# Division of the Gram-matrix unloading between ScalarE and VectorE, with a new placement for the last tile's late products

A Trainium2 kernel in raw Bass, reviewed for correctness before it was run.

## The reference

~~~python
import numpy as np
import jax
import jax.numpy as jnp
def _softmax(x, axis=-1):
    return jax.nn.softmax(x, axis=axis)
def _gelu(x):
    return jax.nn.gelu(x, approximate=True)
def _silu(x):
    return jax.nn.silu(x)
def _sigmoid(x):
    return jax.nn.sigmoid(x)
def _layernorm(x, axis=-1, eps=1e-05):
    m = jnp.mean(x, axis=axis, keepdims=True)
    v = jnp.var(x, axis=axis, keepdims=True)
    return (x - m) / jnp.sqrt(v + eps)
def _scatter_add(tgt, idx, src, axis=0):
    return tgt.at[idx].add(src)
def _segment_sum(src, seg, n):
    return jax.ops.segment_sum(src, seg, n)
kernel_name = 'mk_dlrm_tower_d1_rec_r8_f0e18f'
def setup_inputs(seed: int=0):
    np.random.seed(seed)
    _w = jnp.asarray
    def _rec_inputs():
        import jax
        import jax.numpy as jnp
        _tk = jax.random.key(seed)
        dense_ctx = jax.random.normal(jax.random.fold_in(_tk, 190), (512, 16), jnp.float32)
        ids = jnp.stack([jax.random.randint(jax.random.fold_in(_tk, 200 + f), (512,), 0, v, jnp.int32) for f, v in enumerate([1250, 125000, 125000, 125000, 12500, 125000, 1000, 1250, 125000, 1000, 1000, 125000, 1250, 1250, 1250, 125000, 1000, 1000, 12500, 125000, 125000, 1250, 1250, 12500, 1250, 12500, 1000, 1000, 1000, 1250, 1250, 125000, 1250, 1250, 12500, 12500, 125000, 125000, 1250, 1000, 125000, 12500, 1000, 12500, 1000, 125000, 12500, 1250, 1250, 12500])], axis=1)
        tbl_0 = 0.05 * jax.random.normal(jax.random.fold_in(_tk, 500 + 0), (1250, 16), jnp.float32)
        tbl_1 = 0.05 * jax.random.normal(jax.random.fold_in(_tk, 500 + 1), (125000, 16), jnp.float32)
        tbl_2 = 0.05 * jax.random.normal(jax.random.fold_in(_tk, 500 + 2), (125000, 16), jnp.float32)
        tbl_3 = 0.05 * jax.random.normal(jax.random.fold_in(_tk, 500 + 3), (125000, 16), jnp.float32)
        tbl_4 = 0.05 * jax.random.normal(jax.random.fold_in(_tk, 500 + 4), (12500, 16), jnp.float32)
        tbl_5 = 0.05 * jax.random.normal(jax.random.fold_in(_tk, 500 + 5), (125000, 16), jnp.float32)
        tbl_6 = 0.05 * jax.random.normal(jax.random.fold_in(_tk, 500 + 6), (1000, 16), jnp.float32)
        tbl_7 = 0.05 * jax.random.normal(jax.random.fold_in(_tk, 500 + 7), (1250, 16), jnp.float32)
        tbl_8 = 0.05 * jax.random.normal(jax.random.fold_in(_tk, 500 + 8), (125000, 16), jnp.float32)
        tbl_9 = 0.05 * jax.random.normal(jax.random.fold_in(_tk, 500 + 9), (1000, 16), jnp.float32)
        tbl_10 = 0.05 * jax.random.normal(jax.random.fold_in(_tk, 500 + 10), (1000, 16), jnp.float32)
        tbl_11 = 0.05 * jax.random.normal(jax.random.fold_in(_tk, 500 + 11), (125000, 16), jnp.float32)
        tbl_12 = 0.05 * jax.random.normal(jax.random.fold_in(_tk, 500 + 12), (1250, 16), jnp.float32)
        tbl_13 = 0.05 * jax.random.normal(jax.random.fold_in(_tk, 500 + 13), (1250, 16), jnp.float32)
        tbl_14 = 0.05 * jax.random.normal(jax.random.fold_in(_tk, 500 + 14), (1250, 16), jnp.float32)
        tbl_15 = 0.05 * jax.random.normal(jax.random.fold_in(_tk, 500 + 15), (125000, 16), jnp.float32)
        tbl_16 = 0.05 * jax.random.normal(jax.random.fold_in(_tk, 500 + 16), (1000, 16), jnp.float32)
        tbl_17 = 0.05 * jax.random.normal(jax.random.fold_in(_tk, 500 + 17), (1000, 16), jnp.float32)
        tbl_18 = 0.05 * jax.random.normal(jax.random.fold_in(_tk, 500 + 18), (12500, 16), jnp.float32)
        tbl_19 = 0.05 * jax.random.normal(jax.random.fold_in(_tk, 500 + 19), (125000, 16), jnp.float32)
        tbl_20 = 0.05 * jax.random.normal(jax.random.fold_in(_tk, 500 + 20), (125000, 16), jnp.float32)
        tbl_21 = 0.05 * jax.random.normal(jax.random.fold_in(_tk, 500 + 21), (1250, 16), jnp.float32)
        tbl_22 = 0.05 * jax.random.normal(jax.random.fold_in(_tk, 500 + 22), (1250, 16), jnp.float32)
        tbl_23 = 0.05 * jax.random.normal(jax.random.fold_in(_tk, 500 + 23), (12500, 16), jnp.float32)
        tbl_24 = 0.05 * jax.random.normal(jax.random.fold_in(_tk, 500 + 24), (1250, 16), jnp.float32)
        tbl_25 = 0.05 * jax.random.normal(jax.random.fold_in(_tk, 500 + 25), (12500, 16), jnp.float32)
        tbl_26 = 0.05 * jax.random.normal(jax.random.fold_in(_tk, 500 + 26), (1000, 16), jnp.float32)
        tbl_27 = 0.05 * jax.random.normal(jax.random.fold_in(_tk, 500 + 27), (1000, 16), jnp.float32)
        tbl_28 = 0.05 * jax.random.normal(jax.random.fold_in(_tk, 500 + 28), (1000, 16), jnp.float32)
        tbl_29 = 0.05 * jax.random.normal(jax.random.fold_in(_tk, 500 + 29), (1250, 16), jnp.float32)
        tbl_30 = 0.05 * jax.random.normal(jax.random.fold_in(_tk, 500 + 30), (1250, 16), jnp.float32)
        tbl_31 = 0.05 * jax.random.normal(jax.random.fold_in(_tk, 500 + 31), (125000, 16), jnp.float32)
        tbl_32 = 0.05 * jax.random.normal(jax.random.fold_in(_tk, 500 + 32), (1250, 16), jnp.float32)
        tbl_33 = 0.05 * jax.random.normal(jax.random.fold_in(_tk, 500 + 33), (1250, 16), jnp.float32)
        tbl_34 = 0.05 * jax.random.normal(jax.random.fold_in(_tk, 500 + 34), (12500, 16), jnp.float32)
        tbl_35 = 0.05 * jax.random.normal(jax.random.fold_in(_tk, 500 + 35), (12500, 16), jnp.float32)
        tbl_36 = 0.05 * jax.random.normal(jax.random.fold_in(_tk, 500 + 36), (125000, 16), jnp.float32)
        tbl_37 = 0.05 * jax.random.normal(jax.random.fold_in(_tk, 500 + 37), (125000, 16), jnp.float32)
        tbl_38 = 0.05 * jax.random.normal(jax.random.fold_in(_tk, 500 + 38), (1250, 16), jnp.float32)
        tbl_39 = 0.05 * jax.random.normal(jax.random.fold_in(_tk, 500 + 39), (1000, 16), jnp.float32)
        tbl_40 = 0.05 * jax.random.normal(jax.random.fold_in(_tk, 500 + 40), (125000, 16), jnp.float32)
        tbl_41 = 0.05 * jax.random.normal(jax.random.fold_in(_tk, 500 + 41), (12500, 16), jnp.float32)
        tbl_42 = 0.05 * jax.random.normal(jax.random.fold_in(_tk, 500 + 42), (1000, 16), jnp.float32)
        tbl_43 = 0.05 * jax.random.normal(jax.random.fold_in(_tk, 500 + 43), (12500, 16), jnp.float32)
        tbl_44 = 0.05 * jax.random.normal(jax.random.fold_in(_tk, 500 + 44), (1000, 16), jnp.float32)
        tbl_45 = 0.05 * jax.random.normal(jax.random.fold_in(_tk, 500 + 45), (125000, 16), jnp.float32)
        tbl_46 = 0.05 * jax.random.normal(jax.random.fold_in(_tk, 500 + 46), (12500, 16), jnp.float32)
        tbl_47 = 0.05 * jax.random.normal(jax.random.fold_in(_tk, 500 + 47), (1250, 16), jnp.float32)
        tbl_48 = 0.05 * jax.random.normal(jax.random.fold_in(_tk, 500 + 48), (1250, 16), jnp.float32)
        tbl_49 = 0.05 * jax.random.normal(jax.random.fold_in(_tk, 500 + 49), (12500, 16), jnp.float32)
        _rk = jax.random.fold_in(_tk, 7)
        W_top1 = 0.0283866 * jax.random.normal(jax.random.fold_in(_tk, 801), (1241, 512), jnp.float32)
        W_top2 = 0.0441942 * jax.random.normal(jax.random.fold_in(_tk, 802), (512, 256), jnp.float32)
        W_top3 = 0.0625 * jax.random.normal(jax.random.fold_in(_tk, 803), (256, 1), jnp.float32)
        b_top1 = jnp.zeros((512,), jnp.float32)
        b_top2 = jnp.zeros((256,), jnp.float32)
        return (dense_ctx, ids, tbl_0, tbl_1, tbl_2, tbl_3, tbl_4, tbl_5, tbl_6, tbl_7, tbl_8, tbl_9, tbl_10, tbl_11, tbl_12, tbl_13, tbl_14, tbl_15, tbl_16, tbl_17, tbl_18, tbl_19, tbl_20, tbl_21, tbl_22, tbl_23, tbl_24, tbl_25, tbl_26, tbl_27, tbl_28, tbl_29, tbl_30, tbl_31, tbl_32, tbl_33, tbl_34, tbl_35, tbl_36, tbl_37, tbl_38, tbl_39, tbl_40, tbl_41, tbl_42, tbl_43, tbl_44, tbl_45, tbl_46, tbl_47, tbl_48, tbl_49, W_top1, b_top1, W_top2, b_top2, W_top3)
    dense_ctx, ids, tbl_0, tbl_1, tbl_2, tbl_3, tbl_4, tbl_5, tbl_6, tbl_7, tbl_8, tbl_9, tbl_10, tbl_11, tbl_12, tbl_13, tbl_14, tbl_15, tbl_16, tbl_17, tbl_18, tbl_19, tbl_20, tbl_21, tbl_22, tbl_23, tbl_24, tbl_25, tbl_26, tbl_27, tbl_28, tbl_29, tbl_30, tbl_31, tbl_32, tbl_33, tbl_34, tbl_35, tbl_36, tbl_37, tbl_38, tbl_39, tbl_40, tbl_41, tbl_42, tbl_43, tbl_44, tbl_45, tbl_46, tbl_47, tbl_48, tbl_49, W_top1, b_top1, W_top2, b_top2, W_top3 = _rec_inputs()
    def _L0_rec_setup():
        import jax, jax.numpy as jnp
        import numpy as np
        _NUM_FIELDS = 50
        _I_IDX, _J_IDX = np.triu_indices(_NUM_FIELDS, k=1)
        key = jax.random.key(seed)
        x = jax.random.normal(key, (2048, _NUM_FIELDS, 16), dtype=jnp.float32)
        return {'x': x}
    _L0_rec_all = _L0_rec_setup()
    _L0_rec_in = {k: v for k, v in _L0_rec_all.items() if k in ()}
    del _L0_rec_all
    return {'dense_ctx': dense_ctx, 'ids': ids, 'tbl_0': tbl_0, 'tbl_1': tbl_1, 'tbl_2': tbl_2, 'tbl_3': tbl_3, 'tbl_4': tbl_4, 'tbl_5': tbl_5, 'tbl_6': tbl_6, 'tbl_7': tbl_7, 'tbl_8': tbl_8, 'tbl_9': tbl_9, 'tbl_10': tbl_10, 'tbl_11': tbl_11, 'tbl_12': tbl_12, 'tbl_13': tbl_13, 'tbl_14': tbl_14, 'tbl_15': tbl_15, 'tbl_16': tbl_16, 'tbl_17': tbl_17, 'tbl_18': tbl_18, 'tbl_19': tbl_19, 'tbl_20': tbl_20, 'tbl_21': tbl_21, 'tbl_22': tbl_22, 'tbl_23': tbl_23, 'tbl_24': tbl_24, 'tbl_25': tbl_25, 'tbl_26': tbl_26, 'tbl_27': tbl_27, 'tbl_28': tbl_28, 'tbl_29': tbl_29, 'tbl_30': tbl_30, 'tbl_31': tbl_31, 'tbl_32': tbl_32, 'tbl_33': tbl_33, 'tbl_34': tbl_34, 'tbl_35': tbl_35, 'tbl_36': tbl_36, 'tbl_37': tbl_37, 'tbl_38': tbl_38, 'tbl_39': tbl_39, 'tbl_40': tbl_40, 'tbl_41': tbl_41, 'tbl_42': tbl_42, 'tbl_43': tbl_43, 'tbl_44': tbl_44, 'tbl_45': tbl_45, 'tbl_46': tbl_46, 'tbl_47': tbl_47, 'tbl_48': tbl_48, 'tbl_49': tbl_49, 'W_top1': W_top1, 'b_top1': b_top1, 'W_top2': W_top2, 'b_top2': b_top2, 'W_top3': W_top3}
def reference(dense_ctx, ids, tbl_0, tbl_1, tbl_2, tbl_3, tbl_4, tbl_5, tbl_6, tbl_7, tbl_8, tbl_9, tbl_10, tbl_11, tbl_12, tbl_13, tbl_14, tbl_15, tbl_16, tbl_17, tbl_18, tbl_19, tbl_20, tbl_21, tbl_22, tbl_23, tbl_24, tbl_25, tbl_26, tbl_27, tbl_28, tbl_29, tbl_30, tbl_31, tbl_32, tbl_33, tbl_34, tbl_35, tbl_36, tbl_37, tbl_38, tbl_39, tbl_40, tbl_41, tbl_42, tbl_43, tbl_44, tbl_45, tbl_46, tbl_47, tbl_48, tbl_49, W_top1, b_top1, W_top2, b_top2, W_top3):
    import jax
    import jax.numpy as jnp
    def _L0_rec_ref(x):
        import jax, jax.numpy as jnp
        import numpy as np
        _NUM_FIELDS = 50
        _I_IDX, _J_IDX = np.triu_indices(_NUM_FIELDS, k=1)
        gram = jnp.einsum('bid,bjd->bij', x, x)
        return gram[:, _I_IDX, _J_IDX]
    e = jnp.stack([tbl_0[ids[:, 0]], tbl_1[ids[:, 1]], tbl_2[ids[:, 2]], tbl_3[ids[:, 3]], tbl_4[ids[:, 4]], tbl_5[ids[:, 5]], tbl_6[ids[:, 6]], tbl_7[ids[:, 7]], tbl_8[ids[:, 8]], tbl_9[ids[:, 9]], tbl_10[ids[:, 10]], tbl_11[ids[:, 11]], tbl_12[ids[:, 12]], tbl_13[ids[:, 13]], tbl_14[ids[:, 14]], tbl_15[ids[:, 15]], tbl_16[ids[:, 16]], tbl_17[ids[:, 17]], tbl_18[ids[:, 18]], tbl_19[ids[:, 19]], tbl_20[ids[:, 20]], tbl_21[ids[:, 21]], tbl_22[ids[:, 22]], tbl_23[ids[:, 23]], tbl_24[ids[:, 24]], tbl_25[ids[:, 25]], tbl_26[ids[:, 26]], tbl_27[ids[:, 27]], tbl_28[ids[:, 28]], tbl_29[ids[:, 29]], tbl_30[ids[:, 30]], tbl_31[ids[:, 31]], tbl_32[ids[:, 32]], tbl_33[ids[:, 33]], tbl_34[ids[:, 34]], tbl_35[ids[:, 35]], tbl_36[ids[:, 36]], tbl_37[ids[:, 37]], tbl_38[ids[:, 38]], tbl_39[ids[:, 39]], tbl_40[ids[:, 40]], tbl_41[ids[:, 41]], tbl_42[ids[:, 42]], tbl_43[ids[:, 43]], tbl_44[ids[:, 44]], tbl_45[ids[:, 45]], tbl_46[ids[:, 46]], tbl_47[ids[:, 47]], tbl_48[ids[:, 48]], tbl_49[ids[:, 49]]], axis=1)
    z = _L0_rec_ref(e)
    z = z.reshape(z.shape[0], -1)
    h = jnp.concatenate([z, dense_ctx], axis=1)
    h = jnp.maximum(h @ W_top1 + b_top1, 0.0)
    h = jnp.maximum(h @ W_top2 + b_top2, 0.0)
    y = h @ W_top3
    return y
_drawn_inputs = setup_inputs
def setup_inputs(seed=0):
    import zlib
    import numpy as np
    out = dict(_drawn_inputs(seed))
    spreads = {'b_top1': (0.0, 0.1), 'b_top2': (0.0, 0.1)}
    factors = {'tbl_0': 5.47,
     'tbl_1': 4.897,
     'tbl_2': 4.37,
     'tbl_3': 4.44,
     'tbl_4': 4.58,
     'tbl_5': 4.837,
     'tbl_6': 4.315,
     'tbl_7': 4.59,
     'tbl_8': 4.895,
     'tbl_9': 4.638,
     'tbl_10': 4.604,
     'tbl_11': 4.541,
     'tbl_12': 4.307,
     'tbl_13': 4.873,
     'tbl_14': 4.717,
     'tbl_15': 4.489,
     'tbl_16': 4.89,
     'tbl_17': 4.095,
     'tbl_18': 4.721,
     'tbl_19': 5.069,
     'tbl_20': 4.494,
     'tbl_21': 4.711,
     'tbl_22': 4.774,
     'tbl_23': 5.031,
     'tbl_24': 4.527,
     'tbl_25': 4.565,
     'tbl_26': 4.634,
     'tbl_27': 5.207,
     'tbl_28': 4.58,
     'tbl_29': 4.836,
     'tbl_30': 4.932,
     'tbl_31': 5.642,
     'tbl_32': 5.038,
     'tbl_33': 4.625,
     'tbl_34': 5.383,
     'tbl_35': 4.492,
     'tbl_36': 4.617,
     'tbl_37': 4.506,
     'tbl_38': 4.659,
     'tbl_39': 4.278,
     'tbl_40': 4.789,
     'tbl_41': 5.145,
     'tbl_42': 4.726,
     'tbl_43': 4.671,
     'tbl_44': 4.854,
     'tbl_45': 4.564,
     'tbl_46': 4.642,
     'tbl_47': 4.179,
     'tbl_48': 4.746,
     'tbl_49': 4.822}
    for name, (base, spread) in spreads.items():
        noise = np.random.default_rng([zlib.crc32(name.encode()), seed]).standard_normal(out[name].shape)
        drawn = base * np.exp(spread * noise) if base else spread * noise
        out[name] = jnp.asarray(drawn.astype(out[name].dtype))
    for name, factor in factors.items():
        out[name] = (out[name] * factor).astype(out[name].dtype)
    return out
~~~

## The kernel before

This version failed with a data race:

~~~text
PsumBankConflict: PSUM bank conflict (core 0): Activation READ(gram) and the earlier DVE READ(gram) both use PSUM bank 0, partitions 64-95, and nothing orders them: the earlier instruction is DVE instruction #79 and engine Activation is only synchronized with DVE instructions through #73. Two engines may not access one 2048-byte PSUM bank within the same 32-partition quadrant at the same time, reads included and whether or not their bytes overlap (here partitions 64-126 on DVE and 64-126 on Activation): the bank is one single-ported RAM per partition and the hardware does not arbitrate. On trn2 the NEFF runs to completion and NRT reports TRAINIUM_NC_ERROR_TYPE_PSUM_COLLISION (NRT_EXEC_COMPLETED_WITH_ERR, code 1004), a colliding read can return corrupted data and a colliding Activation or DVE write is mostly dropped; measured for every pairing of a PE write, an Activation read or write and a DVE read or write in one block, clean across quadrants and across banks. Order the two with a semaphore wait, or put them on different banks. (neuron-cc's scheduler fences such pairs, in a pass concourse does not run; Tile serializes the accesses to each PSUM bank.)
Prior Instruction I-762 : DVE TensorCopy wait:S[y_made]>=1 out=[dt.float32@z_set+393216:[[6144, 63], [1, 128], [128, 6]]] in=[dt.float32@gram_set+131074:[[2048, 63], [512, 4], [13, 32], [2, 6]]]  update:S[y_copied1]++1
[cut]
~~~

~~~python
import itertools
from contextlib import ExitStack
import numpy as np
import concourse.bass as bass
from concourse import mybir
P = 128
B = 512
TILES = B // P
F = 50
D = 16
W = 2 * D
ROWS = [1250, 125000, 125000, 125000, 12500, 125000, 1000, 1250, 125000, 1000, 1000, 125000, 1250,
        1250, 1250, 125000, 1000, 1000, 12500, 125000, 125000, 1250, 1250, 12500, 1250, 12500, 1000,
        1000, 1000, 1250, 1250, 125000, 1250, 1250, 12500, 12500, 125000, 125000, 1250, 1000, 125000,
        12500, 1000, 12500, 1000, 125000, 12500, 1250, 1250, 12500]
R = 10
SMALL = [f for f in range(F) if ROWS[f] <= R * P]
LARGE = [f for f in range(F) if ROWS[f] > R * P]
SLOTS = SMALL + LARGE
NS = len(SMALL)
NL = len(LARGE)
H1 = 512
H2 = 256
Q = 4
QP = P // Q
SIDE = 64
CH = 12
GC = CH + 1
XS = 1
YS = XS + CH
MS = YS + CH
HALF = NL // 2
UPPER = NS - 1
MID = UPPER + NS
LATE = MID + CH
COLS = LATE + CH - 1
WIDE = SIDE - 1
XB = COLS - WIDE
XA = CH // 2
AHEAD = 4
BC = 4
SC = 3
NBC = -(-NS // BC)
NSC = -(-NS // SC)
ROUND = 1.5 * 2 ** 23
TABLE_PARTS = [(0, SC), (SC, 3 * SC), (3 * SC, 6 * SC), (6 * SC, NS)]
def field_groups(size):
    return [(a, min(a + size, NS)) for a in range(0, NS, size)]
def build_tower(nc, ids, ids_t, extra, small, w1, w2, b2, w3, ident_in, iota_in, out, *tables):
    f32 = mybir.dt.float32
    bf16 = mybir.dt.bfloat16
    i32 = mybir.dt.int32
    ALU = mybir.AluOpType
    ACT = mybir.ActivationFunctionType
    AX = mybir.AxisListType
    ctx = ExitStack()
    with ctx:
        def sb(name, shape, dt=f32):
            return ctx.enter_context(nc.sbuf_tensor(name, shape, dt))
        def ps(name, shape):
            return ctx.enter_context(nc.psum_tensor(name, shape, f32))
        def sem(name):
            return ctx.enter_context(nc.semaphore(name))
        ids_sb = sb("ids_sb", [P, TILES, F], i32)
        ids_t_sb = sb("ids_t_sb", [NS, B], i32)
        ident = sb("ident", [P, P])
        iota = sb("iota", [P, 3 + R])
        table = sb("table", [P, NS, R * D])
        w1_sb = sb("w1_sb", [P, CH, H1])
        w2_sb = sb("w2_sb", [P, H1 // P, H2])
        b2_sb = sb("b2_sb", [1, H2])
        w3_sb = sb("w3_sb", [P, H2])
        ident_bf = sb("ident_bf", [P, P], bf16)
        quot_f = sb("quot_f", [NS, B])
        quot_t = sb("quot_t", [P, B], bf16)
        quot = sb("quot", [P, TILES, NS])
        rem = sb("rem", [P, TILES, NS])
        mask = sb("mask", [P, TILES, NS, R])
        onehot = sb("onehot", [P, 2, NS, P])
        square = sb("square", [P, BC * P])
        picked = sb("picked", [P, 3, SC, D, R])
        fixed = sb("fixed", [P, 2, 2 * NS - 1, W])
        moving = sb("moving", [P, TILES, MS, W])
        scols = sb("scols", [P, 2, QP, COLS])
        mcols = sb("mcols", [P, 2, QP, MS])
        z = sb("z", [P, TILES, CH, P])
        ones = sb("ones", [1, P])
        h1 = sb("h1", [P, H1])
        h1t = sb("h1t", [P, H1 // P, P])
        h2w = sb("h2w", [P, H2])
        y = sb("y", [P, TILES])
        gram = ps("gram", [P, Q, 512])
        p1 = ps("p1", [P, H1])
        pt = ps("pt", [P, BC * P])
        psm = ps("psm", [P, 2, 512])
        ids_loaded = sem("ids_loaded")
        ids_t_loaded = sem("ids_t_loaded")
        consts_loaded = sem("consts_loaded")
        tables_loaded = [sem(f"tables_loaded{n}") for n in range(len(TABLE_PARTS))]
        w1_loaded = sem("w1_loaded")
        w2_loaded = sem("w2_loaded")
        extra_loaded = sem("extra_loaded")
        mid_gathered = [sem(f"mid_gathered{t}") for t in range(TILES)]
        late_gathered = [sem(f"late_gathered{t}") for t in range(TILES)]
        last_gathered = sem("last_gathered")
        selector_ready = sem("selector_ready")
        quot_ready = sem("quot_ready")
        ones_ready = sem("ones_ready")
        bcast_made = sem("bcast_made")
        bcast_used = sem("bcast_used")
        onehot_ready = sem("onehot_ready")
        rows_made = sem("rows_made")
        rows_used = sem("rows_used")
        folded = sem("folded")
        padded = sem("padded")
        smalls_placed = sem("smalls_placed")
        small_cols = sem("small_cols")
        mid_cols = sem("mid_cols")
        late_cols = sem("late_cols")
        mid_upper = sem("mid_upper")
        late_upper = sem("late_upper")
        last_upper = sem("last_upper")
        y_made = sem("y_made")
        x_made = sem("x_made")
        xa_made = sem("xa_made")
        y_copied = [sem(f"y_copied{h}") for h in range(2)]
        x_copied = [sem(f"x_copied{h}") for h in range(2)]
        xa_copied = sem("xa_copied")
        pair_copied = sem("pair_copied")
        sums_made = sem("sums_made")
        h1_ready = sem("h1_ready")
        h1t_made = sem("h1t_made")
        h1t_ready = sem("h1t_ready")
        p2_made = sem("p2_made")
        y_ready = sem("y_ready")
        stored = sem("stored")
        dve_step = sem("dve_step")
        block = ctx.enter_context(nc.Block())
        top_mask = iota[:, 2 + R:3 + R]
        def gram_part(base, h, a, b):
            g = gram[base:base + WIDE, :, 0:QP * GC].rearrange("p q (j c) -> p q j c", c=GC)
            return g[:, :, :, 1 + a:1 + b].rearrange("p q j (k h) -> p q j k h", h=2)[:, :, :, :, h]
        def z_part(t, h, a, b):
            return z[SIDE * h:SIDE * h + WIDE, t, a:b, :].rearrange("p k (q j) -> p q j k", q=Q)
        def copy_y(copy, t, h):
            return copy(z_part(t, h, 0, CH // 2), gram_part(SIDE, h, 0, CH))
        def copy_x(copy, t, h, a, b):
            return copy(z_part(t, h, (CH + a) // 2, (CH + b) // 2), gram_part(0, h, a, b))
        @block.sync
        def _(sp):
            sp.dma_start(ids_sb[:], ids).then_inc(ids_loaded, 16)
            sp.dma_start(ids_t_sb[:], ids_t).then_inc(ids_t_loaded, 16)
            sp.dma_start(iota[:], iota_in).then_inc(consts_loaded, 16)
            sp.dma_start(ident[:], ident_in).then_inc(consts_loaded, 16)
            for n, (a, b) in enumerate(TABLE_PARTS):
                sp.dma_start(table[:, a:b, :], small.rearrange("p (s c) -> p s c", s=NS)[:, a:b, :]
                             ).then_inc(tables_loaded[n], 16)
            sp.dma_start(w1_sb[:], w1.rearrange("p (c n) -> p c n", c=CH)).then_inc(w1_loaded, 16)
            for side in range(2):
                sp.dma_start(z[SIDE * side + WIDE:SIDE * (side + 1)], extra[side:side + 1]).then_inc(extra_loaded, 16)
            sp.dma_start(w2_sb[:], w2.rearrange("(k p) n -> p k n", p=P)).then_inc(w2_loaded, 16)
            sp.dma_start(b2_sb[:], b2).then_inc(w2_loaded, 16)
            sp.dma_start(w3_sb[:], w3.to_broadcast([P, H2])).then_inc(w2_loaded, 16)
            sp.wait_ge(y_ready, TILES)
            sp.dma_start(out.rearrange("(p t) o -> p (t o)", t=TILES), y[:]).then_inc(stored, 16)
            sp.wait_ge(stored, 16)
        @block.gpsimd
        def _(pool):
            pool.wait_ge(ids_loaded, 16)
            for t in range(TILES):
                for n in range(HALF):
                    nc.gpsimd.indirect_dma_start(
                        moving[:, t, YS + n, 0:D], None, tables[n],
                        bass.IndirectOffsetOnAxis(ap=ids_sb[:, t, NS + n:NS + n + 1], axis=0),
                    ).then_inc(mid_gathered[t], 16)
                for n in range(HALF):
                    ins = nc.gpsimd.indirect_dma_start(
                        moving[:, t, XS + n, 0:D], None, tables[HALF + n],
                        bass.IndirectOffsetOnAxis(ap=ids_sb[:, t, NS + HALF + n:NS + HALF + n + 1], axis=0),
                    )
                    if t == TILES - 1 and n >= XA:
                        ins.then_inc(last_gathered, 16)
                    else:
                        ins.then_inc(late_gathered[t], 16)
        @block.scalar
        def _(act):
            act.wait_ge(consts_loaded, 32)
            nc.scalar.copy(ident_bf[:], ident[:]).then_inc(selector_ready, 1)
            def onehots(t):
                for u, (a, b) in enumerate(field_groups(BC)):
                    n = NBC * t + u
                    act.wait_ge(bcast_made, n + 1)
                    if n >= 1:
                        act.wait_ge(onehot_ready, n)
                    nc.scalar.activation(square[:, 0:(b - a) * P], pt[:, 0:(b - a) * P], ACT.Square,
                                         bias=iota[:, 1 + R:2 + R]).then_inc(bcast_used, 1)
                    if t >= 2 and u == 0:
                        act.wait_ge(rows_made, NSC * (t - 1))
                    act.wait_ge(bcast_used, n + 1)
                    nc.scalar.activation(onehot[:, t % 2, a:b, :],
                                         square[:, 0:(b - a) * P].rearrange("p (f b) -> p f b", b=P),
                                         ACT.Relu, bias=1.0, scale=-1.0).then_inc(onehot_ready, 1)
                    yield
            def place_smalls(t):
                act.wait_ge(folded, NSC * (t + 1))
                act.wait_ge(padded, 1)
                nc.scalar.copy(moving[:, t, YS:, D:], fixed[:, t % 2, UPPER:UPPER + CH, 0:D]).then_inc(smalls_placed, 1)
                nc.scalar.copy(moving[:, t, 0:YS, D:], fixed[:, t % 2, UPPER + CH + 1:, 0:D]).then_inc(smalls_placed, 1)
                if t >= 2:
                    act.wait_ge(small_cols, t - 1)
                nc.scalar.copy(fixed[:, t % 2, 0:UPPER, D:], fixed[:, t % 2, UPPER + 1:, 0:D]).then_inc(smalls_placed, 1)
            def raise_mid(t):
                act.wait_ge(mid_cols, t + 1)
                if t >= 2:
                    act.wait_ge(x_made, t - 1)
                    act.wait_ge(y_made, t - 1)
                nc.scalar.activation(scols[:, t % 2, :, MID:LATE], mcols[:, t % 2, :, YS:], ACT.Copy,
                                     scale=top_mask).then_inc(mid_upper, 1)
            def raise_late(t, n):
                act.wait_ge(late_cols, t + 1)
                nc.scalar.activation(scols[:, t % 2, :, LATE:LATE + n], mcols[:, t % 2, :, XS:XS + n], ACT.Copy,
                                     scale=top_mask).then_inc(late_upper, 1)
            def unload_y(t):
                act.wait_ge(y_made, t + 1)
                copy_y(nc.scalar.copy, t, 0).then_inc(y_copied[0], 1)
            def unload_x(t):
                act.wait_ge(x_made, t + 1)
                copy_x(nc.scalar.copy, t, 0, XA if t == TILES - 1 else 0, CH).then_inc(x_copied[0], 1)
            def hidden(t):
                act.wait_ge(sums_made, t + 1)
                if t >= 1:
                    act.wait_ge(h1t_made, t)
                nc.scalar.activation(h1[:], p1[:], ACT.Relu).then_inc(h1_ready, 1)
                act.wait_ge(h1t_made, t + 1)
                if t >= 1:
                    act.wait_ge(p2_made, t)
                nc.scalar.copy(h1t[:], p1[:].rearrange("p (k b) -> p k b", b=P)).then_inc(h1t_ready, 1)
            units = itertools.chain.from_iterable(onehots(t) for t in range(TILES))
            for _ in range(2 * NBC):
                next(units)
            place_smalls(0)
            for _ in range(4):
                next(units)
            raise_mid(0)
            for _ in range(4, NBC):
                next(units)
            place_smalls(1)
            for _ in range(AHEAD):
                next(units)
            raise_late(0, CH - 1)
            for _ in units:
                pass
            for t in range(TILES - 1):
                if t >= 1:
                    raise_late(t, CH - 1)
                unload_y(t)
                unload_x(t)
                if t + 2 < TILES:
                    place_smalls(t + 2)
                raise_mid(t + 1)
                hidden(t)
            t = TILES - 1
            unload_y(t)
            raise_late(t, XA - 1)
            act.wait_ge(xa_made, 1)
            copy_x(nc.scalar.copy, t, 0, 0, XA).then_inc(xa_copied, 1)
            copy_x(nc.scalar.copy, t, 1, 0, XA).then_inc(xa_copied, 1)
            unload_x(t)
            hidden(t)
        @block.vector
        def _(dve):
            steps = [0]
            def step(ins):
                steps[0] += 1
                ins.then_inc(dve_step, 1)
                dve.wait_ge(dve_step, steps[0])
            nc.vector.memset(ones[:], 1.0).then_inc(ones_ready, 1)
            step(nc.vector.memset(quot_t[:], 0.0))
            step(nc.vector.memset(fixed[:, :, UPPER:, D:], 0.0))
            step(nc.vector.memset(fixed[:, :, 0:UPPER, 0:D], 0.0))
            nc.vector.memset(moving[:, :, 0, 0:D], 0.0).then_inc(padded, 1)
            dve.wait_ge(ids_t_loaded, 16)
            step(nc.vector.tensor_scalar(quot_f[:], ids_t_sb[:], -(R - 1) / 2, 1.0 / R, ALU.add, ALU.mult))
            nc.vector.tensor_scalar(quot_t[0:NS, :], quot_f[:], ROUND, -ROUND, ALU.add, ALU.add).then_inc(quot_ready, 1)
            dve.wait_ge(ids_loaded, 16)
            step(nc.vector.tensor_scalar(quot[:], ids_sb[:, :, 0:NS], -(R - 1) / 2, 1.0 / R, ALU.add, ALU.mult))
            step(nc.vector.tensor_scalar(quot[:], quot[:], ROUND, -ROUND, ALU.add, ALU.add))
            step(nc.vector.scalar_tensor_tensor(rem[:], quot[:], -float(R), ids_sb[:, :, 0:NS],
                                                ALU.mult, ALU.add))
            for r in range(R):
                ins = nc.vector.tensor_scalar(mask[:, :, :, r], rem[:], float(r), None, ALU.is_equal)
            step(ins)
            def fold(t, u):
                m = NSC * t + u
                a, b = field_groups(SC)[u]
                dve.wait_ge(rows_used, m + 1)
                if t >= 2 and u == 0:
                    dve.wait_ge(smalls_placed, 3 * (t - 1))
                nc.vector.tensor_reduce(fixed[:, t % 2, UPPER + a:UPPER + b, 0:D], picked[:, m % 3, 0:b - a], AX.X,
                                        ALU.add).then_inc(folded, 1)
            def pick(t, u):
                m = NSC * t + u
                a, b = field_groups(SC)[u]
                k = b - a
                dve.wait_ge(rows_made, m + 1)
                if m >= 3:
                    dve.wait_ge(folded, m - 2)
                nc.vector.tensor_tensor(picked[:, m % 3, 0:k],
                                        psm[:, m % 2, 0:k * R * D].rearrange("p (f r d) -> p f d r", r=R, d=D),
                                        mask[:, t, a:b, :].unsqueeze(2).to_broadcast([P, k, D, R]),
                                        ALU.mult).then_inc(rows_used, 1)
            def smalls(t, first, last):
                for u in range(first, last):
                    pick(t, u)
                    fold(t, u)
            def turn_smalls(t):
                dve.wait_ge(smalls_placed, 3 * (t + 1))
                if t >= 2:
                    dve.wait_ge(x_made, t - 1)
                    dve.wait_ge(y_made, t - 1)
                nc.vector.transpose(scols[:, t % 2, :, 0:MID].rearrange("p j s -> p s j"),
                                    fixed[:, t % 2]).then_inc(small_cols, 1)
            def turn_mid(t):
                dve.wait_ge(mid_gathered[t], 16 * HALF)
                nc.vector.transpose(mcols[:, t % 2, :, YS:].rearrange("p j s -> p s j"),
                                    moving[:, t, YS:]).then_inc(mid_cols, 1)
            def turn_late(t, n):
                dve.wait_ge(late_gathered[t], 16 * n)
                nc.vector.transpose(mcols[:, t % 2, :, 0:XS + n].rearrange("p j s -> p s j"),
                                    moving[:, t, 0:XS + n]).then_inc(late_cols, 1)
            def unload_y(t):
                dve.wait_ge(y_made, t + 1)
                copy_y(nc.vector.tensor_copy, t, 1).then_inc(y_copied[1], 1)
            def unload_pair(t):
                dve.wait_ge(y_copied[1], t + 1)
                nc.vector.tensor_copy(z[SIDE:SIDE + 1, t, 0, :].rearrange("p (q j) -> p q j", q=Q),
                                      gram[0:1, :, 0:QP * GC].rearrange("p q (j c) -> p q j c", c=GC)[:, :, :, 0]
                                      ).then_inc(pair_copied, 1)
            def unload_x(t):
                dve.wait_ge(x_made, t + 1)
                copy_x(nc.vector.tensor_copy, t, 1, XA if t == TILES - 1 else 0, CH).then_inc(x_copied[1], 1)
            def last_layer(t):
                if t == 0:
                    dve.wait_ge(w2_loaded, 48)
                dve.wait_ge(p2_made, t + 1)
                nc.vector.scalar_tensor_tensor(h2w[:], pt[:, H2 * (t % 2):H2 * (t % 2 + 1)], 0.0, w3_sb[:],
                                               ALU.max, ALU.mult, accum_out=y[:, t:t + 1]).then_inc(y_ready, 1)
            smalls(0, 0, NSC)
            smalls(1, 0, 2)
            turn_smalls(0)
            smalls(1, 2, 5)
            turn_mid(0)
            smalls(1, 5, NSC)
            smalls(2, 0, 2)
            turn_smalls(1)
            smalls(2, 2, AHEAD)
            for t in range(TILES - 1):
                turn_late(t, HALF)
                if t + 2 < TILES:
                    smalls(t + 2, AHEAD, NSC)
                unload_y(t)
                dve.wait_ge(x_made, t + 1)
                unload_pair(t)
                unload_x(t)
                if t + 3 < TILES:
                    smalls(t + 3, 0, AHEAD)
                if t >= 1:
                    turn_smalls(t + 1)
                turn_mid(t + 1)
                last_layer(t)
                if t == 0:
                    turn_smalls(2)
            t = TILES - 1
            unload_y(t)
            turn_late(t, XA)
            dve.wait_ge(xa_made, 1)
            unload_pair(t)
            dve.wait_ge(last_gathered, 16 * (HALF - XA))
            step(nc.vector.transpose(mcols[:, t % 2, :, XS + XA:YS].rearrange("p j s -> p s j"),
                                     moving[:, t, XS + XA:YS]))
            nc.vector.tensor_scalar(scols[:, t % 2, :, LATE + XA - 1:], mcols[:, t % 2, :, XS + XA - 1:YS - 1],
                                    top_mask, None, ALU.mult).then_inc(last_upper, 1)
            unload_x(t)
            last_layer(t)
        @block.tensor
        def _(pe):
            def broadcast(t, u):
                n = NBC * t + u
                a, b = field_groups(BC)[u]
                if n >= 1:
                    pe.wait_ge(bcast_used, n)
                for f in range(a, b):
                    ins = nc.tensor.matmul(pt[:, (f - a) * P:(f - a + 1) * P], ident_bf[:, f:f + 1].to_broadcast([P, P]),
                                           quot_t[:, P * t:P * (t + 1)], start=True, stop=True)
                ins.then_inc(bcast_made, 1)
            def select(t, u):
                m = NSC * t + u
                a, b = field_groups(SC)[u]
                if m >= 2:
                    pe.wait_ge(rows_used, m - 1)
                pe.wait_ge(onehot_ready, NBC * t + -(-b // BC))
                for n, piece in enumerate(TABLE_PARTS):
                    if t == 0 and a == piece[0]:
                        pe.wait_ge(tables_loaded[n], 16)
                for f in range(a, b):
                    ins = nc.tensor.matmul(psm[:, m % 2, (f - a) * R * D:(f - a + 1) * R * D],
                                           onehot[:, t % 2, f, :], table[:, f, :], start=True, stop=True)
                ins.then_inc(rows_made, 1)
            def product_y(t, j, q):
                return nc.tensor.matmul(gram[SIDE:SIDE + WIDE, q, GC * j + 1:GC * (j + 1)],
                                        scols[QP * q:QP * (q + 1), t % 2, j, 0:WIDE],
                                        mcols[QP * q:QP * (q + 1), t % 2, j, YS:], start=True, stop=True)
            def product_x(t, j, q, a, b, cols):
                return nc.tensor.matmul(gram[0:cols - XB, q, GC * j + a:GC * j + b],
                                        scols[QP * q:QP * (q + 1), t % 2, j, XB:cols],
                                        mcols[QP * q:QP * (q + 1), t % 2, j, a:b], start=True, stop=True)
            def products(t):
                pe.wait_ge(small_cols, t + 1)
                pe.wait_ge(mid_upper, t + 1)
                pe.wait_ge(late_upper, t + 1)
                if t >= 1:
                    for h in range(2):
                        pe.wait_ge(y_copied[h], t)
                        pe.wait_ge(x_copied[h], t)
                    pe.wait_ge(pair_copied, t)
                for j in range(QP):
                    for q in range(Q):
                        x = product_x(t, j, q, 0, GC, COLS)
                    for q in range(Q):
                        y = product_y(t, j, q)
                    if j == QP - 1:
                        x.then_inc(x_made, 1)
                        y.then_inc(y_made, 1)
                    yield
            def products_y(t):
                pe.wait_ge(small_cols, t + 1)
                pe.wait_ge(mid_upper, t + 1)
                for h in range(2):
                    pe.wait_ge(y_copied[h], t)
                for j in range(QP):
                    for q in range(Q):
                        ins = product_y(t, j, q)
                ins.then_inc(y_made, 1)
            def products_xa(t):
                pe.wait_ge(late_upper, t + 1)
                for h in range(2):
                    pe.wait_ge(x_copied[h], t)
                pe.wait_ge(pair_copied, t)
                for j in range(QP):
                    for q in range(Q):
                        ins = product_x(t, j, q, 0, XS + XA, LATE + XA - 1)
                ins.then_inc(xa_made, 1)
            def products_xb(t):
                pe.wait_ge(last_upper, 1)
                for j in range(QP):
                    for q in range(Q):
                        ins = product_x(t, j, q, XS + XA, YS, COLS)
                ins.then_inc(x_made, 1)
            def first_layer(t):
                for h in range(2):
                    pe.wait_ge(y_copied[h], t + 1)
                if t == 0:
                    pe.wait_ge(w1_loaded, 16)
                    pe.wait_ge(extra_loaded, 32)
                else:
                    pe.wait_ge(h1t_ready, t)
                half = CH // 2
                for n, c in enumerate([*range(1, half), 0, *range(half, CH)]):
                    if c == 0:
                        pe.wait_ge(pair_copied, t + 1)
                    if c == half and t == TILES - 1:
                        pe.wait_ge(xa_copied, 2)
                    if c == (half if t < TILES - 1 else half + XA // 2):
                        for h in range(2):
                            pe.wait_ge(x_copied[h], t + 1)
                    ins = nc.tensor.matmul(p1[:], z[:, t, c, :], w1_sb[:, c, :],
                                           start=(n == 0), stop=(n == CH - 1))
                    if n == CH - 1:
                        ins.then_inc(sums_made, 1)
                    yield
            def second_layer(t):
                if t == 0:
                    pe.wait_ge(w2_loaded, 48)
                    pe.wait_ge(bcast_used, NBC * TILES)
                if t >= 2:
                    pe.wait_ge(y_ready, t - 1)
                sums = pt[:, H2 * (t % 2):H2 * (t % 2 + 1)]
                nc.tensor.matmul(sums, ones[:], b2_sb[:], start=True, stop=False)
                pe.wait_ge(h1_ready, t + 1)
                for k in range(H1 // P):
                    ins = nc.tensor.transpose(p1[:, P * k:P * (k + 1)], h1[:, P * k:P * (k + 1)], ident[:])
                ins.then_inc(h1t_made, 1)
                pe.wait_ge(h1t_ready, t + 1)
                for k in range(H1 // P):
                    ins = nc.tensor.matmul(sums, h1t[:, k, :], w2_sb[:, k, :],
                                           start=False, stop=(k == H1 // P - 1))
                ins.then_inc(p2_made, 1)
            pe.wait_ge(selector_ready, 1)
            pe.wait_ge(quot_ready, 1)
            pe.wait_ge(consts_loaded, 32)
            pe.wait_ge(ones_ready, 1)
            for u in range(4):
                broadcast(0, u)
            for u in range(NSC):
                if u + 4 < NBC:
                    broadcast(0, u + 4)
                else:
                    broadcast(1, u - 3)
                select(0, u)
            broadcast(1, 6)
            for u in range(NSC):
                if u < NBC:
                    broadcast(2, u)
                select(1, u)
            for u in range(AHEAD):
                broadcast(3, u)
                select(2, u)
            for t in range(TILES - 1):
                pairs = products(t)
                if t + 2 < TILES:
                    for u in range(AHEAD, NSC):
                        if t == 0 and u < NBC:
                            broadcast(3, u)
                        select(t + 2, u)
                        for _ in itertools.islice(pairs, 7):
                            pass
                for _ in pairs:
                    pass
                layer = first_layer(t)
                if t + 3 < TILES:
                    for u in range(AHEAD):
                        select(t + 3, u)
                        for _ in itertools.islice(layer, 3):
                            pass
                for _ in layer:
                    pass
                second_layer(t)
            t = TILES - 1
            products_y(t)
            layer = first_layer(t)
            for _ in range(CH // 2 - 1):
                next(layer)
            products_xa(t)
            products_xb(t)
            for _ in layer:
                pass
            second_layer(t)
def pair_index(i, j):
    return i * (2 * F - i - 1) // 2 + j - i - 1
def weight_rows():
    pairs = F * (F - 1) // 2
    bias, zero = pairs + D, pairs + D + 1
    rows = np.full((P, CH), zero)
    fixed = ([(i, False) for i in range(1, NS)] + [(i, True) for i in range(NS)] + [(i, True) for i in range(NS, F - 1)])
    for first, slots, chunk in ((0, range(YS, MS), 0), (XB, range(XS, YS), CH // 2)):
        for p in range(WIDE):
            i, up = fixed[first + p]
            for n, s in enumerate(slots):
                if up:
                    j = NS + s - YS if s >= YS else NS + HALF + s - XS
                else:
                    j = s - YS if s >= YS else CH + 1 + s
                if (j < i) if not up and s >= YS else (i < j):
                    rows[SIDE * (n % 2) + p, chunk + n // 2] = pair_index(*sorted((SLOTS[i], SLOTS[j])))
    rows[SIDE, 0] = pair_index(*sorted((SLOTS[CH], SLOTS[CH + 1])))
    rows[WIDE] = pairs + np.arange(CH)
    rows[P - 1, :D - CH + 1] = np.append(pairs + np.arange(CH, D), bias)
    return rows
def kernel(**inputs):
    import concourse.bacc as bacc
    from concourse.bass_utils import run_bass_kernel_spmd
    a = {k: np.asarray(v) for k, v in inputs.items()}
    w1 = np.concatenate([a["W_top1"], a["b_top1"][None], np.zeros((1, H1), np.float32)])
    ids = a["ids"][:, SLOTS]
    packed = [np.concatenate([a[f"tbl_{f}"].reshape(-1, R * D),
                              np.zeros((P - ROWS[f] // R, R * D), np.float32)]) for f in SMALL]
    dense = np.concatenate([a["dense_ctx"].reshape(P, TILES, D).transpose(2, 1, 0), np.ones((1, TILES, P), np.float32),
                            np.zeros((2 * CH - D - 1, TILES, P), np.float32)])
    arrays = {
        "ids": ids.reshape(P, TILES * F),
        "ids_t": ids[:, :NS].reshape(P, TILES, NS).transpose(2, 1, 0).reshape(NS, B),
        "extra": dense.reshape(2, CH, TILES, P).transpose(0, 2, 1, 3).reshape(2, TILES * CH * P),
        "small": np.stack(packed, 1).reshape(P, NS * R * D),
        "w1": w1[weight_rows()].reshape(P, CH * H1),
        "w2": a["W_top2"],
        "b2": a["b_top2"][None],
        "w3": a["W_top3"].reshape(1, H2),
        "ident": np.eye(P, dtype=np.float32),
        "iota": np.concatenate([np.arange(P)[:, None], np.tile(np.arange(R), (P, 1)), -np.arange(P)[:, None],
                                (np.arange(P)[:, None] % W < D)], 1).astype(np.float32),
    }
    arrays = {f"in_{name}": np.ascontiguousarray(x) for name, x in arrays.items()}
    nc = bacc.Bacc("TRN2", target_bir_lowering=False, num_devices=1)
    args = []
    for name, x in arrays.items():
        args.append(nc.dram_tensor(name, x.shape, mybir.dt.from_np(x.dtype), kind="ExternalInput").ap())
    out = nc.dram_tensor("y_out", (B, 1), mybir.dt.float32, kind="ExternalOutput").ap()
    tabs = []
    for f in LARGE:
        arrays[f"tbl_{f}"] = x = np.ascontiguousarray(a[f"tbl_{f}"])
        tabs.append(nc.dram_tensor(f"tbl_{f}", x.shape, mybir.dt.from_np(x.dtype), kind="ExternalInput").ap())
    args[2] = args[2].rearrange("p (t c b) -> p t c b", c=CH, t=TILES)
    args[0] = args[0].rearrange("p (t f) -> p t f", t=TILES)
    build_tower(nc, *args, out, *tabs)
    return run_bass_kernel_spmd(nc, [arrays], core_ids=[0]).results[0]["y_out"]
~~~

## The change

The earlier version had both engines read the same half of the Gram banks at once. This version gives VectorE the Y half (partitions 64–126) and ScalarE the X half (partitions 0–62) together with the single pair column, so each engine stays in its own pair of quadrants. In the last tile, the products that depend on the latest gathers are written over the Y half once it has been unloaded. Both engines then unload them by bank: banks 0–1 on ScalarE and banks 2–3 on VectorE.

~~~diff
--- before.py
+++ after.py
@@ -121,12 +121,12 @@
         late_upper = sem("late_upper")
         last_upper = sem("last_upper")
         y_made = sem("y_made")
         x_made = sem("x_made")
-        xa_made = sem("xa_made")
-        y_copied = [sem(f"y_copied{h}") for h in range(2)]
-        x_copied = [sem(f"x_copied{h}") for h in range(2)]
-        xa_copied = sem("xa_copied")
+        last_made = sem("last_made")
+        y_copied = sem("y_copied")
+        x_copied = sem("x_copied")
+        last_copied = [sem(f"last_copied{n}") for n in range(2)]
         pair_copied = sem("pair_copied")
         sums_made = sem("sums_made")
         h1_ready = sem("h1_ready")
         h1t_made = sem("h1t_made")
@@ -143,10 +143,13 @@
         def z_part(t, h, a, b):
             return z[SIDE * h:SIDE * h + WIDE, t, a:b, :].rearrange("p k (q j) -> p q j k", q=Q)
         def copy_y(copy, t, h):
             return copy(z_part(t, h, 0, CH // 2), gram_part(SIDE, h, 0, CH))
-        def copy_x(copy, t, h, a, b):
-            return copy(z_part(t, h, (CH + a) // 2, (CH + b) // 2), gram_part(0, h, a, b))
+        def copy_x(copy, t, h, b):
+            return copy(z_part(t, h, CH // 2, (CH + b) // 2), gram_part(0, h, 0, b))
+        def copy_last(copy, t, h, n):
+            return copy(z_part(t, h, (CH + XA) // 2, CH)[:, 2 * n:2 * n + 2],
+                        gram_part(SIDE, h, XA, CH)[:, 2 * n:2 * n + 2])
         @block.sync
         def _(sp):
             sp.dma_start(ids_sb[:], ids).then_inc(ids_loaded, 16)
             sp.dma_start(ids_t_sb[:], ids_t).then_inc(ids_t_loaded, 16)
@@ -219,14 +222,17 @@
             def raise_late(t, n):
                 act.wait_ge(late_cols, t + 1)
                 nc.scalar.activation(scols[:, t % 2, :, LATE:LATE + n], mcols[:, t % 2, :, XS:XS + n], ACT.Copy,
                                      scale=top_mask).then_inc(late_upper, 1)
-            def unload_y(t):
-                act.wait_ge(y_made, t + 1)
-                copy_y(nc.scalar.copy, t, 0).then_inc(y_copied[0], 1)
             def unload_x(t):
                 act.wait_ge(x_made, t + 1)
-                copy_x(nc.scalar.copy, t, 0, XA if t == TILES - 1 else 0, CH).then_inc(x_copied[0], 1)
+                b = CH if t < TILES - 1 else XA
+                copy_x(nc.scalar.copy, t, 0, b).then_inc(x_copied, 1)
+                copy_x(nc.scalar.copy, t, 1, b).then_inc(x_copied, 1)
+                act.wait_ge(y_copied, 2 * (t + 1))
+                nc.scalar.copy(z[SIDE:SIDE + 1, t, 0, :].rearrange("p (q j) -> p q j", q=Q),
+                               gram[0:1, :, 0:QP * GC].rearrange("p q (j c) -> p q j c", c=GC)[:, :, :, 0]
+                               ).then_inc(pair_copied, 1)
             def hidden(t):
                 act.wait_ge(sums_made, t + 1)
                 if t >= 1:
                     act.wait_ge(h1t_made, t)
@@ -252,21 +258,19 @@
                 pass
             for t in range(TILES - 1):
                 if t >= 1:
                     raise_late(t, CH - 1)
-                unload_y(t)
                 unload_x(t)
                 if t + 2 < TILES:
                     place_smalls(t + 2)
                 raise_mid(t + 1)
                 hidden(t)
             t = TILES - 1
-            unload_y(t)
             raise_late(t, XA - 1)
-            act.wait_ge(xa_made, 1)
-            copy_x(nc.scalar.copy, t, 0, 0, XA).then_inc(xa_copied, 1)
-            copy_x(nc.scalar.copy, t, 1, 0, XA).then_inc(xa_copied, 1)
             unload_x(t)
+            act.wait_ge(last_made, 1)
+            for h in range(2):
+                copy_last(nc.scalar.copy, t, h, 0).then_inc(last_copied[0], 1)
             hidden(t)
         @block.vector
         def _(dve):
             steps = [0]
@@ -329,17 +333,10 @@
                 nc.vector.transpose(mcols[:, t % 2, :, 0:XS + n].rearrange("p j s -> p s j"),
                                     moving[:, t, 0:XS + n]).then_inc(late_cols, 1)
             def unload_y(t):
                 dve.wait_ge(y_made, t + 1)
-                copy_y(nc.vector.tensor_copy, t, 1).then_inc(y_copied[1], 1)
-            def unload_pair(t):
-                dve.wait_ge(y_copied[1], t + 1)
-                nc.vector.tensor_copy(z[SIDE:SIDE + 1, t, 0, :].rearrange("p (q j) -> p q j", q=Q),
-                                      gram[0:1, :, 0:QP * GC].rearrange("p q (j c) -> p q j c", c=GC)[:, :, :, 0]
-                                      ).then_inc(pair_copied, 1)
-            def unload_x(t):
-                dve.wait_ge(x_made, t + 1)
-                copy_x(nc.vector.tensor_copy, t, 1, XA if t == TILES - 1 else 0, CH).then_inc(x_copied[1], 1)
+                for h in range(2):
+                    copy_y(nc.vector.tensor_copy, t, h).then_inc(y_copied, 1)
             def last_layer(t):
                 if t == 0:
                     dve.wait_ge(w2_loaded, 48)
                 dve.wait_ge(p2_made, t + 1)
@@ -358,11 +355,8 @@
                 turn_late(t, HALF)
                 if t + 2 < TILES:
                     smalls(t + 2, AHEAD, NSC)
                 unload_y(t)
-                dve.wait_ge(x_made, t + 1)
-                unload_pair(t)
-                unload_x(t)
                 if t + 3 < TILES:
                     smalls(t + 3, 0, AHEAD)
                 if t >= 1:
                     turn_smalls(t + 1)
@@ -372,16 +366,16 @@
                     turn_smalls(2)
             t = TILES - 1
             unload_y(t)
             turn_late(t, XA)
-            dve.wait_ge(xa_made, 1)
-            unload_pair(t)
             dve.wait_ge(last_gathered, 16 * (HALF - XA))
             step(nc.vector.transpose(mcols[:, t % 2, :, XS + XA:YS].rearrange("p j s -> p s j"),
                                      moving[:, t, XS + XA:YS]))
             nc.vector.tensor_scalar(scols[:, t % 2, :, LATE + XA - 1:], mcols[:, t % 2, :, XS + XA - 1:YS - 1],
                                     top_mask, None, ALU.mult).then_inc(last_upper, 1)
-            unload_x(t)
+            dve.wait_ge(last_made, 1)
+            for h in range(2):
+                copy_last(nc.vector.tensor_copy, t, h, 1).then_inc(last_copied[1], 1)
             last_layer(t)
         @block.tensor
         def _(pe):
             def broadcast(t, u):
@@ -409,20 +403,19 @@
             def product_y(t, j, q):
                 return nc.tensor.matmul(gram[SIDE:SIDE + WIDE, q, GC * j + 1:GC * (j + 1)],
                                         scols[QP * q:QP * (q + 1), t % 2, j, 0:WIDE],
                                         mcols[QP * q:QP * (q + 1), t % 2, j, YS:], start=True, stop=True)
-            def product_x(t, j, q, a, b, cols):
-                return nc.tensor.matmul(gram[0:cols - XB, q, GC * j + a:GC * j + b],
+            def product_x(t, j, q, a, b, cols, base=0):
+                return nc.tensor.matmul(gram[base:base + cols - XB, q, GC * j + a:GC * j + b],
                                         scols[QP * q:QP * (q + 1), t % 2, j, XB:cols],
                                         mcols[QP * q:QP * (q + 1), t % 2, j, a:b], start=True, stop=True)
             def products(t):
                 pe.wait_ge(small_cols, t + 1)
                 pe.wait_ge(mid_upper, t + 1)
                 pe.wait_ge(late_upper, t + 1)
                 if t >= 1:
-                    for h in range(2):
-                        pe.wait_ge(y_copied[h], t)
-                        pe.wait_ge(x_copied[h], t)
+                    pe.wait_ge(y_copied, 2 * t)
+                    pe.wait_ge(x_copied, 2 * t)
                     pe.wait_ge(pair_copied, t)
                 for j in range(QP):
                     for q in range(Q):
                         x = product_x(t, j, q, 0, GC, COLS)
@@ -434,32 +427,30 @@
                     yield
             def products_y(t):
                 pe.wait_ge(small_cols, t + 1)
                 pe.wait_ge(mid_upper, t + 1)
-                for h in range(2):
-                    pe.wait_ge(y_copied[h], t)
+                pe.wait_ge(y_copied, 2 * t)
                 for j in range(QP):
                     for q in range(Q):
                         ins = product_y(t, j, q)
                 ins.then_inc(y_made, 1)
-            def products_xa(t):
+            def products_x(t):
                 pe.wait_ge(late_upper, t + 1)
-                for h in range(2):
-                    pe.wait_ge(x_copied[h], t)
+                pe.wait_ge(x_copied, 2 * t)
                 pe.wait_ge(pair_copied, t)
                 for j in range(QP):
                     for q in range(Q):
                         ins = product_x(t, j, q, 0, XS + XA, LATE + XA - 1)
-                ins.then_inc(xa_made, 1)
-            def products_xb(t):
+                ins.then_inc(x_made, 1)
+            def products_last(t):
                 pe.wait_ge(last_upper, 1)
+                pe.wait_ge(y_copied, 2 * (t + 1))
                 for j in range(QP):
                     for q in range(Q):
-                        ins = product_x(t, j, q, XS + XA, YS, COLS)
-                ins.then_inc(x_made, 1)
+                        ins = product_x(t, j, q, XS + XA, YS, COLS, SIDE)
+                ins.then_inc(last_made, 1)
             def first_layer(t):
-                for h in range(2):
-                    pe.wait_ge(y_copied[h], t + 1)
+                pe.wait_ge(y_copied, 2 * (t + 1))
                 if t == 0:
                     pe.wait_ge(w1_loaded, 16)
                     pe.wait_ge(extra_loaded, 32)
                 else:
@@ -467,13 +458,12 @@
                 half = CH // 2
                 for n, c in enumerate([*range(1, half), 0, *range(half, CH)]):
                     if c == 0:
                         pe.wait_ge(pair_copied, t + 1)
-                    if c == half and t == TILES - 1:
-                        pe.wait_ge(xa_copied, 2)
-                    if c == (half if t < TILES - 1 else half + XA // 2):
-                        for h in range(2):
-                            pe.wait_ge(x_copied[h], t + 1)
+                        pe.wait_ge(x_copied, 2 * (t + 1))
+                    if c == half + XA // 2 and t == TILES - 1:
+                        pe.wait_ge(last_copied[0], 2)
+                        pe.wait_ge(last_copied[1], 2)
                     ins = nc.tensor.matmul(p1[:], z[:, t, c, :], w1_sb[:, c, :],
                                            start=(n == 0), stop=(n == CH - 1))
                     if n == CH - 1:
                         ins.then_inc(sums_made, 1)
@@ -539,10 +529,10 @@
             products_y(t)
             layer = first_layer(t)
             for _ in range(CH // 2 - 1):
                 next(layer)
-            products_xa(t)
-            products_xb(t)
+            products_x(t)
+            products_last(t)
             for _ in layer:
                 pass
             second_layer(t)
 def pair_index(i, j):
~~~

## The check

The check is the build for the chip, then a run in the instruction-level simulator with its race detector on. The run must end, and the outputs must be finite and agree with the reference within bounds. The ways it can end:

A. it passes
B. a data race: two accesses to the same memory (SBUF, PSUM or DRAM) that nothing orders, a PSUM bank conflict among them
C. a semaphore race: a wait that different increments can meet, or an increment or clear that is not ordered with a wait and can change what the wait sees
D. deadlock or hang: instructions wait on each other for ever, whether the build finds the cycle, the simulator stops, or the run times out
E. NaN or inf turns up in an output or on the way
F. wrong values: finite, but they differ from the reference by more than the check allows
G. a read of memory that was never written or still holds another tile's data, or an access out of bounds
H. the build refuses the kernel: no space, an operand or instruction that the hardware rules do not allow, or a check of the builder such as low-precision accumulation
I. the chip stops the program with an error

## The review, before the run

Constants: NS = 26, NL = 24, YS = 13, MS = 25, LATE = 63, COLS = 74, XB = 11, XA = 6. `gram` fills four banks, one per q. `p1`, `pt` and `psm` fill the other four.

**Bank × quadrant, tiles 0–2.** `unload_y` on DVE reads `gram[64:127]` (quadrants 2–3). ACT's `copy_x` and pair copy read `gram[0:63]` and `gram[0:1]` (quadrants 0–1). ACT may start at `x_made` while PE still writes the last Y products, but those land in quadrants 2–3. The Trainium skill's PSUM page says different quadrants of one bank do not collide. Before rewriting, PE waits for `y_copied` 2t, `x_copied` 2t and `pair_copied` t.

**Last tile.** `products_last` writes partitions 64–126, columns 13j+7..13j+12, after `pe.wait_ge(y_copied, 2 * (t + 1))`, so the Y read is over. ACT may still read quadrants 0–1, which is clean. After `last_made`, `[:, 2 * n:2 * n + 2]` gives ACT banks 0–1 and DVE banks 2–3. Row tile q always writes bank q, so no two row tiles share a bank.

**`pt` halves share a bank.** PE's second layer of tile 1 has no `y_ready` wait, while DVE reads the other half in `last_layer(0)`. `first_layer(1)` waits for `y_copied` 4. That increment comes from `unload_y(1)`, which follows `last_layer(0)` in DVE order. Tiles 2 and 3 are covered the same way by 6 and 8.

**`z`.** DVE writes chunks 0–5 and ACT writes chunks 6–11. The pair row `z[64, t, 0]` overlaps DVE's h = 1 copy, and ACT first does `act.wait_ge(y_copied, 2 * (t + 1))`. PE reads chunks 1–5 after `y_copied`, and chunk 0 onward after `pair_copied` and `x_copied`. In tile 3 it reads chunks 9–11 after both `last_copied` semaphores reach 2. `extra` fills only partitions 63 and 127.

**Counts.** `y_copied` and `x_copied` each gain 2 per tile and end at 8. `x_made`, `y_made`, `pair_copied`, `late_upper` and `mid_upper` end at 4. Each changed semaphore has a single incrementing engine.

**Least trusted place.** `turn_smalls(2)` runs twice: under `if t == 0` and again through `turn_smalls(t + 1)` at t = 1. `small_cols` therefore reaches 4 before `turn_smalls(3)`, and `products_y(3)` waits for 4. It also waits for `mid_upper` 4, which needs `turn_mid(3)`, issued after `turn_smalls(3)` on DVE. The repeated transpose is likewise before `turn_mid(2)`, hence before `products(2)`, and `fixed[:, 0]` still holds tile 2. It is redundant but ordered.

**DVE's dropped `x_made` wait.** Reuse of `mcols` is still covered: the last Y product follows the last X product in PE order, so `y_made` implies both. `turn_smalls` and `raise_mid` keep explicit waits.

**Deadlock, tile 3.**
- `products_y` leads to DVE `unload_y`, then `turn_late` and ACT `raise_late`.
- `products_x` follows, then the ACT copies.
- In parallel DVE raises `last_upper`, which releases `products_last`, then both `copy_last` pairs and the remaining chunks.
- Nothing waits backwards. In tile 0, ACT's new wait on `y_copied` depends only on DVE's `smalls(2, …)` and `y_made`, which need PE selects not blocked by ACT.

**Stale reads.** In tile 3, `products_x` writes rows 0–56, but ACT copies 63 rows. Rows 57–62 hold finite tile-2 values. They stand for slots i ≥ 43 against j ≤ 43, so `weight_rows` gives them the zero row.

**Layout.** XA is even, so the parity h in `gram_part(SIDE, h, XA, CH)` matches chunks 9–11. Row p still means `scols` column 11 + p. The pair weight `rows[SIDE, 0]` replaces the unused entry i = j = 1.

**Build.** The new matmul reuses `product_y`'s partition range, with 63 rows. The copies have at most four dimensions, and both engines already copied between halves. No reference to a removed semaphore or helper remains.

A 90%, B 4%, C 1%, D 2%, E 0.5%, F 1.5%, G 0.5%, H 0.5%, I 0%.

Forecast: A

## The result

The version passed the check. It also gave the right result on a Trainium2 chip.

## Why

**What the earlier failure shows.** The earlier version stopped on a VectorE read and a ScalarE read of `gram`, bank 0, partitions 64–95, with nothing ordering them. The printed VectorE instruction waits for `y_made` ≥ 1, which makes it tile 0's `copy_y` with h = 1. ScalarE's `unload_y` read the same partitions for h = 0. The old code divided the work by parity h, which selects alternate columns of the same banks and quadrants.

**Tiles 0 to 2.** VectorE now takes both parities of partitions 64–126: `copy_y(nc.vector.tensor_copy, t, h).then_inc(y_copied, 1)`. ScalarE takes both parities of partitions 0–62, plus row 0 for the pair. The two engines read quadrants 2–3 and quadrants 0–1, so they need no mutual order on `gram`. Keeping even one parity of the Y half on ScalarE, with no wait between the engines, would have left the old conflict in place.

**The pair row.** `z[SIDE:SIDE + 1, t, 0, :]` lies inside the region that VectorE's h = 1 copy writes. ScalarE first does `act.wait_ge(y_copied, 2 * (t + 1))`. With a target of 2t + 1, only the h = 0 copy would be known to be done, and h = 1 could race with the pair or overwrite it.

**Reuse of `gram`.** Before the next tile's products, PE waits for `y_copied` 2t, `x_copied` 2t and `pair_copied` t. Each unload adds two to its own semaphore and each semaphore has one incrementing engine, so the targets 2, 4, 6 and 8 are exact. A target left at t would by itself be met too early, although in this code `first_layer` of the tile before has already made PE wait for the same counts.

**The last tile.** `products_last` writes its late X columns into partitions 64–126, which VectorE has just read. `pe.wait_ge(y_copied, 2 * (t + 1))` is 8 here, so all Y reads are finished. ScalarE may still be reading `products_x` results, but in quadrants 0–1.

Both engines then read the same quadrants, and `[:, 2 * n:2 * n + 2]` keeps them apart by bank: q = 0–1 on ScalarE, q = 2–3 on VectorE. Dividing these copies by h would have recreated the original conflict.

**Values in the last tile.** Columns 13j+7 to 13j+12 map to chunks 9–11, and XA = 6 is even, so the parity still matches the weight rows. `products_x` writes 57 rows, while `copy_x` reads 63. Rows 57–62 hold tile 2's finite values. They stand for i from 43 to 48 against j from 38 to 43. The test `i < j` is false for all of them, so their weight rows are zero.

**Waits that went away.** VectorE no longer waits for `x_made` in its unloading. In `products`, the Y product that raises `y_made` follows the X product that raises `x_made` in PE order, so `y_made` still covers the reads of `mcols`. PE's reuse of the `pt` bank in tile 1 is covered because `first_layer(1)` needs `y_copied` 4, and `unload_y(1)` follows `last_layer(0)` on VectorE.

**The repeated transpose.** `turn_smalls(2)` runs at t = 0 and again at t = 1, so `small_cols` is one ahead in tile 3. `products_y(3)` also waits for `mid_upper` 4. That needs `turn_mid(3)`, which follows `turn_smalls(3)` on VectorE.

**What is not settled.** The pass confirms the whole, not each wait. No run with one wait removed is shown. The earlier report is cut, so whether it listed further conflicts is unknown.

## On a chip

A simulator pass alone leaves open whether the silicon really tolerates two engines in different quadrants of one bank; the skill's PSUM page reports such pairs measured clean, and the vendor note it quotes, which puts the rule per partition, does not forbid them either. Here a Trainium2 run gave the right result, which agrees with that, but how many runs it had is not shown.

## The review in hindsight

The forecast was right. The deciding step was to replace "which engine reads which columns" by "which bank and quadrant". It found quadrants 2–3 against 0–1 in tiles 0–2, and then the bank split `[:, 2 * n:2 * n + 2]` in the last tile, the one place where both engines read the same quadrants of `gram`.

The review closed the less obvious suspicions by code. The `pt` bank is covered through `y_copied` 4 and VectorE's program order. The extra `small_cols` count is covered through `mid_upper` 4. The stale rows 57–62 fall on zero weights, worked out from i and j. It also checked the pair row against VectorE's h = 1 copy. No conclusion in it proved wrong, though its line on `z` gives chunks 6–11 to ScalarE alone, while in tile 3 VectorE writes the q = 2–3 part of chunks 9–11.

## What to carry to other kernels

When two engines unload one PSUM tensor, divide the work by bank or by 32-partition quadrant, or order the accesses with a wait. With nothing ordering the engines, a division by columns or by interleaved parity inside one bank and quadrant can still conflict, reads against reads included. When such a change moves work between engines, recount every merged semaphore, and find for each dropped wait the remaining wait that now implies it. Where a region is reused for a later partial result, check that the wait covers every earlier read of those quadrants.
